# A change to a kernel

A Trainium2 kernel in raw Bass. Each change is traced through the code before it is run; then its result is given, and at the end why.

## The inputs

From the reference program:

~~~python
kernel_name = 'mk_sandwich_d1_jaxref_r8_7fdab2'
_drawn_inputs = setup_inputs
def setup_inputs(seed: int=0):
    np.random.seed(seed)
    _w = jnp.asarray
    def _L0_attn_setup():
        import jax, jax.numpy as jnp
        import numpy as np
        B, T, C, R = (8, 128, 128, 64)
        EPS = 1e-05
        key = jax.random.key(seed)
        ks = jax.random.split(key, 8)
        x = jax.random.normal(ks[0], (B, T, C), dtype=jnp.float32)
        W_attn = jax.random.normal(ks[1], (3 * C, C), dtype=jnp.float32) * 0.02
        W_proj = jax.random.normal(ks[2], (C, C), dtype=jnp.float32) * 0.02
        lora_attn_A = jax.random.normal(ks[3], (C, R), dtype=jnp.float32) * 0.02
        lora_attn_B = jax.random.normal(ks[4], (R, 3 * C), dtype=jnp.float32) * 0.02
        lora_proj_A = jax.random.normal(ks[5], (C, R), dtype=jnp.float32) * 0.02
        lora_proj_B = jax.random.normal(ks[6], (R, C), dtype=jnp.float32) * 0.02
        bn_gamma = jnp.ones((3 * C,), dtype=jnp.float32)
        bn_beta = jnp.zeros((3 * C,), dtype=jnp.float32)
        return {'x': x, 'W_attn': W_attn, 'W_proj': W_proj, 'lora_attn_A': lora_attn_A, 'lora_attn_B': lora_attn_B, 'lora_proj_A': lora_proj_A, 'lora_proj_B': lora_proj_B, 'bn_gamma': bn_gamma, 'bn_beta': bn_beta}
    _L0_attn_in = _L0_attn_setup()
    def _L0_ffn_setup():
        import jax, jax.numpy as jnp
        import numpy as np
        E = 16
        F_C = 2.0
        D = 128
        I = 4 * D
        IS = 2 * D
        B, S = (4, 128)
        key = jax.random.key(seed)
        ks = jax.random.split(key, 8)
        w = 0.02
        return {'hidden_states': jax.random.normal(ks[0], (B, S, D), dtype=jnp.float32), 'gate_w': jax.random.normal(ks[1], (E, D), dtype=jnp.float32) * w, 'Wg': jax.random.normal(ks[2], (E, I, D), dtype=jnp.float32) * w, 'Wu': jax.random.normal(ks[3], (E, I, D), dtype=jnp.float32) * w, 'Wd': jax.random.normal(ks[4], (E, D, I), dtype=jnp.float32) * w, 'Sg': jax.random.normal(ks[5], (IS, D), dtype=jnp.float32) * w, 'Su': jax.random.normal(ks[6], (IS, D), dtype=jnp.float32) * w, 'Sd': jax.random.normal(ks[7], (D, IS), dtype=jnp.float32) * w}
    _L0_ffn_in = _L0_ffn_setup()
    _d = {'L0_attn_x': _L0_attn_in['x'], 'L0_attn_W_attn': _L0_attn_in['W_attn'], 'L0_attn_W_proj': _L0_attn_in['W_proj'], 'L0_attn_lora_attn_A': _L0_attn_in['lora_attn_A'], 'L0_attn_lora_attn_B': _L0_attn_in['lora_attn_B'], 'L0_attn_lora_proj_A': _L0_attn_in['lora_proj_A'], 'L0_attn_lora_proj_B': _L0_attn_in['lora_proj_B'], 'L0_attn_bn_gamma': _L0_attn_in['bn_gamma'], 'L0_attn_bn_beta': _L0_attn_in['bn_beta'], 'L0_ffn_gate_w': _L0_ffn_in['gate_w'], 'L0_ffn_Wg': _L0_ffn_in['Wg'], 'L0_ffn_Wu': _L0_ffn_in['Wu'], 'L0_ffn_Wd': _L0_ffn_in['Wd'], 'L0_ffn_Sg': _L0_ffn_in['Sg'], 'L0_ffn_Su': _L0_ffn_in['Su'], 'L0_ffn_Sd': _L0_ffn_in['Sd']}
    _x0 = _d['L0_attn_x']
    _d['L0_attn_x'] = jax.random.normal(jax.random.fold_in(jax.random.key(seed), 1), (16, 256, 128), dtype=_x0.dtype)
    del _x0
    return _d
def setup_inputs(seed=0):
    import zlib
    import numpy as np
    out = dict(_drawn_inputs(seed))
    spreads = {'L0_attn_bn_gamma': (1.0, 0.2), 'L0_attn_bn_beta': (0.0, 0.1)}
    factors = {}
    for name, (base, spread) in spreads.items():
        noise = np.random.default_rng([zlib.crc32(name.encode()), seed]).standard_normal(out[name].shape)
        drawn = base * np.exp(spread * noise) if base else spread * noise
        out[name] = jnp.asarray(drawn.astype(out[name].dtype))
    for name, factor in factors.items():
        out[name] = (out[name] * factor).astype(out[name].dtype)
    return out
~~~

## The kernel

This version passes the check below. Parts that the changes do not touch are left out, as marked.

~~~python
from contextlib import ExitStack
import concourse.bass as bass
from concourse import mybir
F32 = mybir.dt.float32
BF16 = mybir.dt.bfloat16
F16 = mybir.dt.float16
I32 = mybir.dt.int32
ALU = mybir.AluOpType
ACT = mybir.ActivationFunctionType
AX = mybir.AxisListType.X
P = 128
EPS = 1e-5
MASKED = -1.0e30
ds = bass.ds
def pipeline(eng, body, steps, lo, hi, turn=2):
    for n in range(lo):
        body(n // turn, n % turn)
    with eng.Fori(lo // turn, hi // turn) as h:
        for k in range(turn):
            body(h, k)
    for n in range(hi, steps):
        body(n // turn, n % turn)
def stage(h, k, behind, count, turn=2):
    n = turn * h + k - behind
    if isinstance(n, int) and not 0 <= n < count:
        return None
    return n, h + (k - behind) // turn, (k - behind) % turn
def need(eng, semaphore, value):
    if not isinstance(value, int) or value > 0:
        eng.wait_ge(semaphore, value)
def build(nc, x, low_rank_in, attn_w_in, ffn_w_in, w_experts, out):
    TOK = x.shape[0]
    D = x.shape[1]
    NT = TOK // P
    B = TOK // 256
    R = low_rank_in.shape[0]
    E = w_experts.shape[0]
    CAP = TOK * 2 // E
    NS = CAP // P
    IC = w_experts.shape[2] // (3 * P)
    GU = 2 * IC * P
    SC = (ffn_w_in.shape[1] - E) // (3 * P)
    NG = TOK // 512
    NCH = TOK // P
    ROW = D + E
    DIGITS = 15
    FOUR_BIT = 21
    LEFT = (2 * DIGITS - 2 - FOUR_BIT) // 2 + 1
    UPPER = DIGITS - 8
    SIGNED = 3
    UP64 = 2.0 ** 64
    SCALE = float(D) ** -0.5
    W_UP = 64.0
    XB, OB, AHEAD = 4, 4, 4
    assert D == P and CAP == 512 and E * 8 == P and NCH * E == 512 and NG * 2 == DIGITS + 1
    table = nc.dram_tensor("token_table", [TOK, ROW], F32, kind="Internal").ap()
    SHARES = ((0, 1), (2, 3), (4, 5), (6, 7), (8, 9), (10,), (11,), (12,), (14,), (13, 15))
    NPL = len(SHARES)
    planes = [nc.dram_tensor(f"ffn_plane{m}", [TOK, D], F32, kind="Internal").ap() for m in range(NPL)]
    def plane_of(n):
        return [m for m in range(NPL) if n in SHARES[m]][0]
    def opens(n):
        return n == SHARES[plane_of(n)][0]
    def written_before(n):
        share = SHARES[plane_of(n)]
        return share[share.index(n) - 1]
    def closing(m):
        return SHARES[m][-1]
    with ExitStack() as ctx:
        def sb(name, shape, dt=F32):
            return ctx.enter_context(nc.sbuf_tensor(name, shape, dt))
        def sem(name):
            return ctx.enter_context(nc.semaphore(name))
        bank = [ctx.enter_context(nc.psum_tensor(f"bank{i}", [P, 512], F32)) for i in range(8)]
        x_sb = sb("x_sb", [P, NT, D])
        xT = sb("xT", [P, TOK])
        ident = sb("ident", [P, P])
        ident16 = sb("ident16", [P, P], BF16)
        causal = sb("causal", [P, 384], BF16)
        ones16 = sb("ones16", [P, P], F16)
        before = sb("before", [P, P], F16)
        differ = sb("differ", [P, P], F16)
        shift = sb("shift", [P, P], F16)
        same_expert = sb("same_expert", [P, P])
        neg_half = sb("neg_half", [P, 8])
        slot_row = sb("slot_row", [P, CAP], F16)
        slot_col = sb("slot_col", [P, NS, 32])
        scan_keep = sb("scan_keep", [P, E, 32])
        digits = sb("digits", [P, DIGITS + 1, 4], I32)
        digit_shift = sb("digit_shift", [P, DIGITS + 1, 4], I32)
        digit_clamped = sb("digit_clamped", [P, DIGITS + 1, 4], I32)
        digit_bits = sb("digit_bits", [P, DIGITS + 1, 4], I32)
        digit_flip = sb("digit_flip", [P, DIGITS, 4], I32)
        place_shift = sb("place_shift", [P, 2, DIGITS, 4], I32)
        four = sb("four", [P, DIGITS, 4])
        four_bits = sb("four_bits", [P, DIGITS, 4], I32)
        minus_one = sb("minus_one", [P, DIGITS + 1], I32)
        least_count = sb("least_count", [P, 2, 7])
        low_rank = sb("low_rank", [R, 6 * P])
        aat, ab = low_rank[:, 0:P], low_rank[:, P:4 * P]
        pat, pb = low_rank[:, 4 * P:5 * P], low_rank[:, 5 * P:6 * P]
        attn_w = sb("attn_w", [P, 4 * D + 6])
        wa, wp = attn_w[:, 0:3 * D], attn_w[:, 3 * D:4 * D]
        gamma, beta = attn_w[:, 4 * D:4 * D + 3], attn_w[:, 4 * D + 3:4 * D + 6]
        wm_raw = sb("wm_raw", [P, 3 * D])
        wmT = sb("wmT", [P, 3 * D])
        wn = sb("wn", [P, 3, D])
        wmp = sb("wmp", [P, D])
        wmpT = sb("wmpT", [P, D])
        p2T = sb("p2T", [P, D])
        gram = sb("gram", [P, D + 1])
        wgram = sb("wgram", [P, 3 * D])
        bn = sb("bn", [P, 8, 3])
        wns = sb("wns", [P, 3, D])
        bv_wide = sb("bv_wide", [P, P])
        mix = sb("mix", [P, D])
        mix_bias = sb("mix_bias", [P, 1])
        p2T_raw = sb("p2T_raw", [P, D])
        p2T_mean = sb("p2T_mean", [P, 1])
        outw = sb("outw", [P, 2, D])
        ones = sb("ones", [P, P])
        xn = sb("xn", [P, NG, 4, D + 1])
# ... lines 123 to 199 left out
        w_down = sb("w_down", [P, 2, IC * P])
        xg = sb("xg", [P, XB, NS, ROW])
        weight = sb("weight", [P, E, NS])
        xgT_hi = sb("xgT_hi", [P, 2, CAP], F16)
        xgT_lo = sb("xgT_lo", [P, 2, CAP], F16)
        gelu = sb("gelu", [P, 2, CAP])
        hid = sb("hid", [P, 2, IC, CAP])
        eo = sb("eo", [P, OB, NS, D])
        attn_loaded = sem("attn_loaded")
        ffn_loaded = sem("ffn_loaded")
# ... lines 210 to 276 left out
        zeroed = sem("zeroed")
        plane_loaded = [[sem(f"plane_loaded{i}_{seg}") for seg in range(4)] for i in range(2)]
        plane_added = sem("plane_added")
        late_loaded = [sem(f"late_loaded{seg}") for seg in range(4)]
        place_step = sem("place_step")
        places_ready = sem("places_ready")
# ... lines 283 to 292 left out
        idx_step = sem("idx_step")
        gathered = [sem(f"gathered{i}") for i in range(XB)]
        xg_turned = sem("xg_turned")
        xgT_hi_ready = sem("xgT_hi_ready")
# ... lines 297 to 305 left out
        eo_scaled = sem("eo_scaled")
        scattered = [sem(f"scattered{i}") for i in range(OB)]
        sum_loaded = [sem(f"sum_loaded{i}") for i in range(4)]
        fin_step = sem("fin_step")
# ... lines 310 to 316 left out
        PER_MAX, PER_IDX = 2, 3
        PLACES = 4
        EARLY_ZEROS = 2
        FIRST, PER = 12, 3
        SOFT = ((0, 3 * NT // 4), (3 * NT // 4, NT))
        SOFT_STEP = B + 1
        ON_VECTOR = B - 3
        A_STEPS, A_LO, A_HI = B + 7, 8, B - 2
        def expert(n):
            return n if 0 <= n < E else None
        x_v = x.rearrange("(t q) d -> q t d", q=P)
        out_v = out.rearrange("(t q) d -> q t d", q=P)
# ... lines 329 to 331 left out
        TAIL = NPL - 3
# ... lines 333 to 336 left out
        LAST = ((0, 4), (4, 12), (12, 20), (20, 28), (28, 32))
        LAST_LOADS = ((0, 4), (4, 12), (12, 20), (20, 32))
        ON_POOL = (0, 2, 3, 6, 7, 10)
        KEPT = 3
# ... lines 341 to 345 left out
        OUT_BANK = (5, 7, 5, 7, 1, 2, 3, 4)
        def quarters_of(step):
            mine = [((step - 3) // 4, (step - 3) % 4)] if 3 <= step < 3 + 4 * KEPT else []
            return mine + ([(KEPT, step - 13)] if step in (13, 14) else [])
        def normed(g, i, width):
            return xn[:, ds(g, 1), i, 0:width].rearrange("p a d -> p (a d)")
        block = ctx.enter_context(nc.Block())
        @block.sync
        def _(sp):
            for g in range(NG):
                if g >= 4:
                    sp.wait_ge(x_loaded[g % 4], 16 * (g // 4))
                sp.dma_start(x_sb[:, 4 * g:4 * g + 4, :], x_v[:, 4 * g:4 * g + 4, :]).then_inc(x_loaded[g % 4], 16)
            for e in range(2):
                sp.dma_start(w_gu[:, e, :], w_experts[e, :, 0:GU]).then_inc(gu_loaded[e], 16)
            for e in range(2):
                sp.dma_start(w_down[:, e, :], w_experts[e, :, GU:]).then_inc(down_loaded[e], 16)
            def zero(m, lo, hi):
                rows = planes[m].rearrange("(q r) d -> q (r d)", q=P).rearrange("q (b n) -> q b n", n=1024)
                sp.dma_start(rows[:, lo:hi, :], zeros.unsqueeze(1).to_broadcast([P, hi - lo, 1024])).then_inc(zeroed, 16)
            sp.wait_ge(zeros_set, 1)
            for m in range(EARLY_ZEROS):
                for b in range(2):
                    zero(m, 2 * b, 2 * b + 2)
            def load_now(n, k):
                need(sp, vals_done, n - 1)
                sp.dma_start(xT_now[:, k, :], xT[:, ds(256 * n, 256)]).then_inc(xT_now_loaded[k], 16)
            def body(h, k):
                if s := stage(h, k, -1, B):
                    load_now(s[0], s[2])
                if s := stage(h, k, 4, B):
                    n, _, kk = s
                    sp.wait_ge(xr_ready, n + 1)
                    sp.dma_start(table_v[:, ds(2 * n, 2), 0:D], xr[:, kk, :, :]).then_inc(xr_stored[kk], 16)
                if s := stage(h, k, 5, B):
                    n, _, kk = s
                    sp.wait_ge(xrT_ready, n + 1)
                    sp.dma_start(xT[:, ds(256 * n, 256)], xrT[:, kk, :]).then_inc(xrT_kept[kk], 16)
            sp.wait_ge(xT_ready, NG)
            load_now(0, 0)
            pipeline(sp, body, A_STEPS, A_LO, A_HI)
            for p in range(2):
                sp.wait_ge(soft_dve[p], 5)
            sp.dma_start(table_v[:, :, D:ROW], score[:, :, :]).then_inc(score_stored, 16)
            sp.wait_ge(score_stored, 16)
            sp.dma_start(chunked[:, :, :],
                         table.rearrange("(p j) r -> p j r", j=32)[:, :, D:ROW]).then_inc(chunks_loaded, 16)
            for m in range(EARLY_ZEROS, NPL):
                for b in range(2):
                    zero(m, 2 * b, 2 * b + 2)
            def load_plane(m):
                n, k = closing(m), m % 2
                sp.wait_ge(scattered[n % OB], 16 * NS * (n // OB + 1))
                for seg in range(4):
                    t = slice(8 * seg, 8 * seg + 8)
                    if m == TAIL + 1:
                        sp.dma_start(late_place[seg], planes_v[m][:, t, :]).then_inc(late_loaded[seg], 16)
                        continue
                    if m >= 2:
                        sp.wait_ge(plane_added, 4 * (m - 2) + seg + 1)
                    sp.dma_start(arrived[k][:, t, :], planes_v[m][:, t, :]).then_inc(plane_loaded[k][seg], 16)
            for e in range(2, E + 1):
                if e < E:
                    sp.wait_ge(gu_hi_ready, e - 1)
                    sp.wait_ge(gu_lo_ready, e - 1)
                    sp.dma_start(w_gu[:, e % 2, :], w_experts[e, :, 0:GU]).then_inc(gu_loaded[e % 2], 16)
                if e > 2:
                    sp.wait_ge(eo_done, e - 2)
                    sp.dma_start(w_down[:, (e - 1) % 2, :], w_experts[e - 1, :, GU:]).then_inc(down_loaded[(e - 1) % 2], 16)
                for m in range(TAIL + 1):
                    if e == closing(m) + 6:
                        load_plane(m)
            for m in range(TAIL + 1):
                if closing(m) + 6 > E:
                    load_plane(m)
            sp.wait_ge(gu_hi_ready, E)
            sp.wait_ge(gu_lo_ready, E)
            sp.wait_ge(xg_turned, E)
            sp.wait_ge(kept, E)
            load_plane(TAIL + 1)
            sp.wait_ge(scattered[(E - 1) % OB], 16 * NS * (E // OB))
            for i, (lo, hi) in enumerate(LAST_LOADS):
                sp.dma_start(last_place[:, lo:hi, :], planes_v[NPL - 1][:, lo:hi, :]).then_inc(sum_loaded[i], 16)
            for g in range(NG):
                on_pool = sum(p < 2 * g + 2 for p in ON_POOL)
                sp.wait_ge(fin_ready_pool, on_pool)
                need(sp, fin_ready_dve, 2 * g + 2 - on_pool)
                sp.dma_start(out_v[:, 4 * g:4 * g + 4, :], x_sb[:, 4 * g:4 * g + 4, :]).then_inc(stored, 16)
            sp.wait_ge(stored, 16 * NG)
        @block.gpsimd
        def _(pool):
            done = [0]
            def step(ins):
                done[0] += 1
                ins.then_inc(consts_step, 1)
                pool.wait_ge(consts_step, done[0])
            def diagonal(tile, value, base, fill_where=ALU.not_equal):
                return nc.gpsimd.affine_select(out=tile, in_=tile, compare_op=fill_where, fill=value, base=base,
                                               pattern=[[-1, tile.shape[-1]]], channel_multiplier=1)
            step(nc.gpsimd.memset(neg_half[:], -0.5))
            step(nc.gpsimd.memset(ident[:], 0.0))
            step(diagonal(ident[:, :], 1.0, 0))
            step(nc.gpsimd.tensor_copy(ident16[:], ident[:]))
            step(nc.gpsimd.memset(causal[:], 0.0))
            for lo in (0, 256):
                step(nc.gpsimd.affine_select(out=causal[:, lo:lo + P], in_=causal[:, lo:lo + P], compare_op=ALU.is_ge,
                                             fill=-MASKED, base=0, pattern=[[-1, P]], channel_multiplier=1))
            step(nc.gpsimd.memset(ones16[:], 1.0))
            nc.gpsimd.memset(ones[:], 1.0).then_inc(consts_ready, 1)
            def first(h, k):
                if s := stage(h, k, 0, NG):
                    g = s[0]
                    pool.wait_ge(ln1_var, g + 1)
                    need(pool, ln1_done_act, 2 * (g - 1))
                    nc.gpsimd.tensor_tensor(rstd[:, k, :], veps[:, k, :], neg_half[:, 0:4],
                                            ALU.pow).then_inc(ln1_rstd, 1)
            pipeline(pool, first, NG, 2, NG)
            pool.wait_ge(fold_dve, 6)
            nc.gpsimd.tensor_tensor(bn[:, 4, :], bn[:, 3, :], neg_half[:, 0:3], ALU.pow).then_inc(fold_pow, 1)
            step(nc.gpsimd.affine_select(out=before[:, :], in_=ones16[:, :], compare_op=ALU.is_gt, fill=0.0, base=0,
                                         pattern=[[1, P]], channel_multiplier=-1))
            step(nc.gpsimd.memset(shift[:], 0.0))
            step(diagonal(shift[:, :], 1.0, 1))
            step(nc.gpsimd.memset(differ[:], 0.0))
            step(diagonal(differ[:, :], 1.0, 0))
            step(diagonal(differ[:, :], -1.0, 1))
            step(nc.gpsimd.memset(same_expert[:], 0.0))
            for off in range(-(P // E) + 1, P // E):
                step(diagonal(same_expert[:, :], 1.0, E * off))
            step(nc.gpsimd.iota(digits[:], pattern=[[0, DIGITS + 1], [1, 4]], base=1, channel_multiplier=0))
            step(nc.gpsimd.iota(digit_shift[:], pattern=[[-2, DIGITS + 1], [0, 4]], base=2 * DIGITS - 2,
                                channel_multiplier=0))
            step(nc.gpsimd.iota(place_shift[:, 0, :, :], pattern=[[-2, DIGITS], [0, 4]], base=2 * DIGITS - 2 - FOUR_BIT,
                                channel_multiplier=0))
            step(nc.gpsimd.iota(place_shift[:, 1, :, :], pattern=[[2, DIGITS], [0, 4]], base=FOUR_BIT - 2 * DIGITS + 2,
                                channel_multiplier=0))
            step(nc.gpsimd.memset(four[:], 4.0))
            step(nc.gpsimd.iota(minus_one[:], pattern=[[0, DIGITS + 1]], base=-1, channel_multiplier=0))
            step(nc.gpsimd.memset(least_count[:], float(CAP)))
# ... lines 485 to 534 left out
            def gather(n):
                k = n % XB
                pool.wait_ge(idx_step, PER_IDX * (n + 1))
                if n >= XB:
                    pool.wait_ge(xg_turned, n - XB + 1)
                    pool.wait_ge(kept, n - XB + 1)
                pool.sem_inc(pool_waited, 1)
                for t in range(NS):
                    nc.gpsimd.indirect_dma_start(
                        out=xg[:, k, t, :], out_offset=None, in_=table[:, :],
                        in_offset=bass.IndirectOffsetOnAxis(ap=idx[:, n, t:t + 1], axis=0)).then_inc(gathered[k], 16)
            def scatter(n):
                k = n % OB
                if n == 0:
                    pool.wait_ge(zeroed, 32 * NPL)
                if n % PLACES == 0:
                    pool.wait_ge(places_ready, n // PLACES + 1)
                if not opens(n):
                    w = written_before(n)
                    pool.wait_ge(scattered[w % OB], 16 * NS * (w // OB + 1))
                if n < E - 1:
                    pool.wait_ge(eo_scaled, n + 1)
                pool.sem_inc(pool_waited, 1)
                for t in range(NS):
                    if n == E - 1:
                        pool.wait_ge(tail_scaled, t + 1)
                    nc.gpsimd.indirect_dma_start(
                        out=planes[plane_of(n)][:, :],
                        out_offset=bass.IndirectOffsetOnAxis(ap=place[:, n, t:t + 1], axis=0),
                        in_=eo[:, k, t, :], in_offset=None,
                        compute_op=ALU.bypass if opens(n) else ALU.add).then_inc(scattered[k], 16)
            for b in range(2):
                pool.wait_ge(xr_stored[b], 16 * (B // 2))
            pool.wait_ge(score_stored, 16)
            for n in range(AHEAD):
                gather(n)
            for n in range(E):
                if n + AHEAD < E:
                    gather(n + AHEAD)
                scatter(n)
            def last_shift(n):
                lo, hi = LAST[n]
                pool.wait_ge(fin_var, n + 1)
                nc.gpsimd.tensor_tensor(fin_rstd[:, lo:hi], fin_veps[:, lo:hi], neg_half[:, 0:hi - lo],
                                        ALU.pow).then_inc(fin_pow, 1)
                nc.gpsimd.tensor_scalar(fin_minus[:, lo:hi], fin_mv[:, lo:hi, 0], -1.0, None, ALU.mult).then_inc(fin_pow, 1)
                pool.wait_ge(fin_pow, 2 * n + 2)
                nc.gpsimd.tensor_tensor(fin_less[:, lo:hi], fin_minus[:, lo:hi], fin_rstd[:, lo:hi],
                                        ALU.mult).then_inc(fin_shift, 1)
            def last_adds(n):
                lo, hi = LAST[n]
                for p in range(lo // 2, hi // 2):
                    if p in ON_POOL:
                        pool.wait_ge(fin_normed, 2 * p + 2)
                        t = slice(2 * p, 2 * p + 2)
                        nc.gpsimd.tensor_tensor(x_sb[:, t, :], x_sb[:, t, :], hsum[:, t, :],
                                                ALU.add).then_inc(fin_ready_pool, 1)
# ... lines 592 to 596 left out
        def _(pe):
            pe.wait_ge(consts_ready, 1)
            def prepare(part):
# ... lines 600 to 605 left out
                elif part == 1:
# ... lines 607 to 611 left out
                    nc.tensor.transpose(bank[6][:, 0:P], wmp[:, :], ident[:, :]).then_inc(prep_pe, 1)
                else:
                    pe.wait_ge(prep_act, 4)
                    for j in range(3):
# ... lines 616 to 620 left out
            for g in range(NG):
                pe.wait_ge(ln1_done, 2 * g + 2)
                pe.wait_ge(ln1_done_act, 2 * g + 2)
                if g >= 2:
                    pe.wait_ge(xT_ready, g - 1)
                for part in (("turn", "moments") if g < NG - 1 else ("moments", "turn")):
                    for j in range(4):
                        if part == "turn":
                            last = nc.tensor.transpose(bank[g % 2][:, j * P:(j + 1) * P], xn[:, g, j, 0:D],
                                                       ident[:, :])
                        else:
                            last = nc.tensor.matmul(bank[2][:, 0:D + 1], xn[:, g, j, 0:D], xn[:, g, j, :],
                                                    start=g == 0 and j == 0, stop=g == NG - 1 and j == 3)
# ... lines 634 to 659 left out
            def body(h, k):
# ... lines 661 to 700 left out
                if s := stage(h, k, 5, B):
# ... lines 702 to 704 left out
                    if isinstance(n, int) and n + 6 >= B:
                        pe.wait_ge(z_copied, B)
                    else:
                        pe.wait_ge(z_copied, n + 7)
                    for j in range(2):
                        last = nc.tensor.transpose(bank[0][:, 256 + j * P:256 + (j + 1) * P], xr[:, kk, j, :], ident[:, :])
                    last.then_inc(xr_turned, 1)
                if s := stage(h, k, 6, B):
                    n, _, kk = s
                    pe.wait_ge(xrT_ready, n + 1)
                    if isinstance(n, int) and 2 * n >= SOFT[1][0]:
                        pe.wait_ge(exp_done, 2 * B)
                        logits, m = bank[1], n - SOFT[1][0] // 2
                    else:
                        logits, m = bank[7], n
                    for j in range(2):
# ... lines 721 to 723 left out
            def turn_queries(n):
                need(pe, z_copied, n)
                need(pe, xrT_ready, n - 6)
                nc.tensor.matmul(bank[0][:, 0:256], mix[:, :], xT[:, ds(256 * n, 256)],
                                 start=True, stop=True).then_inc(z_done, 1)
# ... lines 729 to 743 left out
            def out_quarter(g, j):
                pe.wait_ge(sh_hid, SC * (g + 1))
                if j == 0 and 2 <= g <= KEPT:
                    pe.wait_ge(sh_out_copied, g - 1)
                for c in range(SC):
                    last = nc.tensor.matmul(bank[OUT_BANK[g]][:, j * D:(j + 1) * D],
                                            shid_of[g][:, c, j * P:(j + 1) * P], sd[:, c, :],
                                            start=c == 0, stop=c == SC - 1)
                if j == 3:
                    last.then_inc(sh_out_done, 1)
            def out_quarters(g, lo, hi):
                for j in range(lo, hi):
                    out_quarter(g, j)
            def sum_counts(i):
                pe.wait_ge(counted, i + 1)
                if i >= SIGNED:
                    pe.wait_ge(counted_act, i - SIGNED + 1)
                nc.tensor.matmul(bank[6][:, 0:7], same_expert[:, :], count[:, :],
                                 start=True, stop=True).then_inc(counts_summed, 1)
# ... lines 763 to 801 left out
            pe.wait_ge(rank_act, 1)
            def look_up(n):
                pe.wait_ge(started_ready, n + 1)
                if n >= 1:
                    pe.wait_ge(idx_step, PER_IDX * n)
                for t in range(NS):
                    last = nc.tensor.matmul(bank[0][:, t * 33:t * 33 + 33], started[:, n % 2, t * P:(t + 1) * P],
                                            rank_steps[:, n, :], start=True, stop=True)
                last.then_inc(looked_up, 1)
            def turn_tokens(n):
                k = n % XB
                pe.wait_ge(gathered[k], 16 * NS * (n // XB + 1))
                if n >= 1:
                    pe.wait_ge(xgT_lo_ready, n)
                for t in range(NS):
                    last = nc.tensor.transpose(bank[1][:, t * P:(t + 1) * P], xg[:, k, t, 0:D], ident[:, :])
                last.then_inc(xg_turned, 1)
            def product(dst, k, c):
                cols = slice(c * P, (c + 1) * P)
                nc.tensor.matmul(dst, w_gu_hi[:, k, cols], xgT_hi[:, k, :], start=True, stop=False)
                nc.tensor.matmul(dst, w_gu_hi[:, k, cols], xgT_lo[:, k, :], start=False, stop=False)
                return nc.tensor.matmul(dst, w_gu_lo[:, k, cols], xgT_hi[:, k, :], start=False, stop=True)
            def gate_up(n, c):
                if c == 0:
                    pe.wait_ge(gu_lo_ready, n + 1)
                    pe.wait_ge(gu_hi_ready, n + 1)
                    pe.wait_ge(xgT_hi_ready, n + 1)
                    pe.wait_ge(xgT_lo_ready, n + 1)
                need(pe, gelu_done, IC * n + c - 1)
                product(bank[2 + c % 2][:, :], n % 2, c).then_inc(gate_done, 1)
                need(pe, hid_done, IC * n + c - 1)
                product(bank[4 + c % 2][:, :], n % 2, IC + c).then_inc(up_done, 1)
            def down(n):
                k = n % 2
                pe.wait_ge(down_loaded[k], 16 * (n // 2 + 1))
                pe.wait_ge(hid_done, IC * (n + 1))
                need(pe, eo_scaled, n - 1)
                tail = n == E - 1
                for t in range(NS):
                    made = bank[2 + t][:, 0:D] if tail else bank[6 + k][:, t * D:(t + 1) * D]
                    for c in range(IC):
                        last = nc.tensor.matmul(made, hid[:, k, c, t * P:(t + 1) * P],
                                                w_down[:, k, c * P:(c + 1) * P], start=c == 0, stop=c == IC - 1)
                    if tail:
                        last.then_inc(tail_done, 1)
                if not tail:
                    last.then_inc(eo_done, 1)
            look_up(0)
            out_quarters(4, 3, 4)
            look_up(1)
            pe.wait_ge(sh_gelu, SC * NG)
            out_quarters(5, 0, 1)
            look_up(2)
            out_quarters(5, 1, 2)
            look_up(3)
            out_quarters(5, 2, 3)
            look_up(4)
            out_quarters(5, 3, 4)
            pe.wait_ge(sh_up, SC * NG)
            out_quarters(6, 0, 4)
            out_quarters(7, 0, 4)
            pe.wait_ge(sh_out_copied, 5)
            turn_tokens(0)
            pe.wait_ge(sh_out_copied, NG)
            for n in range(E + 1):
                if n < E:
                    gate_up(n, 0)
                if n >= 1:
                    down(n - 1)
                if n < E:
                    gate_up(n, 1)
                if n + 1 < E:
                    turn_tokens(n + 1)
                if n < E:
                    gate_up(n, 2)
                if n + AHEAD + 1 < E:
                    look_up(n + AHEAD + 1)
                if n < E:
                    gate_up(n, 3)
            pe.wait_ge(eo_scaled, E - 1)
            pe.wait_ge(tail_scaled, NS)
            def sum_tail(b):
                if b % 2 == 0:
                    pe.wait_ge(plane_loaded[TAIL % 2][b // 2], 16 * (TAIL // 2 + 1))
                nc.tensor.matmul(bank[b][:, :], ident[:, :], arrived[TAIL % 2][:, 4 * b:4 * b + 4, :],
                                 start=True, stop=False)
            def sum_running(b):
                if b % 2 == 0:
                    pe.wait_ge(plane_added, 4 * (TAIL - 1) + b // 2 + 1)
                nc.tensor.matmul(bank[b][:, :], ident[:, :], hsum[:, 4 * b:4 * b + 4, :], start=False, stop=False)
            def sum_late(b):
                if b % 2 == 0:
                    pe.wait_ge(late_loaded[b // 2], 16)
                nc.tensor.matmul(bank[b][:, :], ident[:, :], late_place[b // 2][:, b % 2 * 4:b % 2 * 4 + 4, :],
                                 start=False, stop=False)
            def sum_last(b):
                for i, (lo, hi) in enumerate(LAST_LOADS):
                    if lo == 4 * b:
                        pe.wait_ge(sum_loaded[i], 16)
                nc.tensor.matmul(bank[b][:, :], ident[:, :], last_place[:, 4 * b:4 * b + 4, :],
                                 start=False, stop=True).then_inc(summed, 1)
            for b in range(8):
                sum_tail(b)
            for b in range(8):
                sum_running(b)
            for b in range(4):
                sum_late(b)
            sum_last(0)
            for b in range(4, 8):
                sum_late(b)
                sum_last(b - 3)
            for b in range(5, 8):
                sum_last(b)
        @block.scalar
        def _(act):
            act.dma_start(low_rank[:, :], low_rank_in).then_inc(attn_loaded, 16)
            act.dma_start(attn_w[:, :], attn_w_in).then_inc(attn_loaded, 16)
            act.dma_start(ffn_w[:, :], ffn_w_in).then_inc(ffn_loaded, 16)
            def prepare(part):
                if part == 0:
                    act.wait_ge(prep_pe, 2)
                    nc.scalar.activation(wm_raw[:, :], bank[3][:, 0:384], ACT.Copy).then_inc(prep_act, 1)
                    nc.scalar.activation(wmp[:, :], bank[4][:, 0:D], ACT.Copy).then_inc(prep_act, 1)
                elif part == 1:
                    act.wait_ge(prep_pe, 4)
                    nc.scalar.activation(wmT[:, :].rearrange("p (r k) -> p k r", k=3),
                                         bank[5][:, 0:384].rearrange("p (k r) -> p k r", k=3),
                                         ACT.Copy).then_inc(prep_act, 1)
                    nc.scalar.activation(wmpT[:, :], bank[6][:, 0:P], ACT.Copy).then_inc(prep_act, 1)
                else:
                    act.wait_ge(prep_pe, 6)
                    nc.scalar.activation(wn[:, :, :], bank[3][:, 0:384].rearrange("p (k r) -> p k r", k=3),
                                         ACT.Copy).then_inc(prep_act, 1)
                    nc.scalar.activation(p2T_raw[:, :], bank[4][:, 0:D], ACT.Copy).then_inc(prep_act, 1)
            def first_norm(h, k):
                if s := stage(h, k, 0, NG):
                    g, _, kk = s
                    act.wait_ge(ln1_shift, g + 1)
                    for i in range(2, 4):
                        nc.scalar.activation(normed(g, i, D), x_sb[:, ds(4 * g + i, 1), :].rearrange("p a d -> p (a d)"),
                                             ACT.Identity, bias=shiftm[:, kk, i:i + 1],
                                             scale=rstd[:, kk, i:i + 1]).then_inc(ln1_done_act, 1)
# ... lines 944 to 987 left out
            def soft_exponents(p):
                act.wait_ge(soft_dve[p], 2)
                lo, hi = SOFT[p]
                nc.scalar.activation(logit[:, lo:hi, :], logit[:, lo:hi, :], ACT.Exp).then_inc(soft_exp[p], 1)
            def copy_queries(n, k):
                act.wait_ge(z_done, n + 1)
                need(act, scores_done, n - 1)
                nc.scalar.activation(zT[:, k, :], bank[0][:, 0:256], ACT.Identity,
                                     bias=mix_bias[:, 0:1]).then_inc(z_copied, 1)
# ... lines 997 to 1004 left out
            def count_signs(i):
                k = i % 2
                act.wait_ge(search_step, FIRST + PER * i)
                nc.scalar.activation(below[:, :], cand[:, k, 3:4].bitcast(F32), ACT.Copy, scale=UP64).then_inc(below_ready, 1)
                act.wait_ge(below_ready, i - SIGNED + 1)
                nc.scalar.activation(signs[:, :], by_expert[:, :], ACT.Sign, bias=below[:, 0:1],
                                     scale=UP64 * (1.0 - 2.0 ** -24), accum_out=count[:, 2:3]).then_inc(counted_act, 1)
            def shared(g):
                for c in range(SC):
                    if SIGNED <= SC * g + c < DIGITS:
                        count_signs(SC * g + c)
                    act.wait_ge(sh_gate_done, SC * g + c + 1)
                    need(act, sh_hid, SC * (g - 1) + c + 1)
                    nc.scalar.activation(sgelu[:, c, :], bank[1 + c][:, :], ACT.Gelu).then_inc(sh_gelu, 1)
                    act.wait_ge(sh_up_done, SC * g + c + 1)
                    nc.scalar.activation(sup[:, c, :], bank[3 + c][:, :], ACT.Copy).then_inc(sh_up, 1)
                    for of, j in quarters_of(SC * g + c - 1):
                        if j == 3:
                            keep_out(of)
            def keep_out(g):
                act.wait_ge(sh_out_done, g + 1)
                nc.scalar.activation(hsum[:, 4 * g:4 * g + 4, :],
                                     bank[OUT_BANK[g]][:, :].rearrange("p (j d) -> p j d", d=D),
                                     ACT.Copy).then_inc(sh_out_copied, 1)
# ... lines 1029 to 1031 left out
            def weights_hi(n):
                k = n % 2
                act.wait_ge(gu_loaded[k], 16 * (n // 2 + 1))
                need(act, up_done, IC * (n - 1))
                nc.scalar.activation(w_gu_hi[:, k, :], w_gu[:, k, :], ACT.Copy, scale=W_UP).then_inc(gu_hi_ready, 1)
            def tokens_hi(n):
                act.wait_ge(xg_turned, n + 1)
                need(act, up_done, IC * (n - 1))
                nc.scalar.activation(xgT_hi[:, n % 2, :], bank[1][:, :], ACT.Copy).then_inc(xgT_hi_ready, 1)
            def gelus(n, c):
                act.wait_ge(gate_done, IC * n + c + 1)
                need(act, hid_done, IC * n + c - 1)
                nc.scalar.activation(gelu[:, c % 2, :], bank[2 + c % 2][:, :], ACT.Gelu,
                                     scale=1.0 / W_UP).then_inc(gelu_done, 1)
# ... lines 1046 to 1068 left out
        def _(dve):
# ... lines 1070 to 1090 left out
            def shift_and_norm(g, k, i):
                if i == 0:
                    dve.wait_ge(ln1_rstd, g + 1)
                    need(dve, ln1_done_act, 2 * (g - 1))
                    nc.vector.scalar_tensor_tensor(out=shiftm[:, k, :], in0=mv[:, k, :, 0], scalar=-1.0,
                                                   in1=rstd[:, k, :], op0=ALU.mult, op1=ALU.mult).then_inc(ln1_shift, 1)
                nc.vector.tensor_scalar(normed(g, i, D), x_sb[:, ds(4 * g + i, 1), :].rearrange("p a d -> p (a d)"),
                                        mv[:, k, i, 0:1], rstd[:, k, i:i + 1], ALU.subtract,
                                        ALU.mult).then_inc(ln1_done, 1)
# ... lines 1100 to 1203 left out
            def soft_less_max(p):
                lo, hi = SOFT[p]
                dve.wait_ge(logits_done, hi // 2)
                lg = bank[(7, 1)[p]][:, 0:(hi - lo) * E].rearrange("p (t e) -> p t e", e=E)
                nc.vector.tensor_reduce(rmax[:, lo:hi], lg, AX, ALU.max).then_inc(soft_dve[p], 1)
                dve.wait_ge(soft_dve[p], 1)
                nc.vector.tensor_tensor(logit[:, lo:hi, :], lg, rmax[:, lo:hi].unsqueeze(2).to_broadcast([P, hi - lo, E]),
                                        ALU.subtract).then_inc(soft_dve[p], 1)
            def soft_sum(p):
                lo, hi = SOFT[p]
                dve.wait_ge(soft_exp[p], 1)
                nc.vector.tensor_reduce(rsum[:, lo:hi], logit[:, lo:hi, :], AX, ALU.add).then_inc(soft_dve[p], 1)
            def soft_scale(p):
                lo, hi = SOFT[p]
                dve.wait_ge(soft_dve[p], 3)
                nc.vector.reciprocal(rinv[:, lo:hi], rsum[:, lo:hi]).then_inc(soft_dve[p], 1)
                dve.wait_ge(soft_dve[p], 4)
                nc.vector.tensor_tensor(score[:, lo:hi, :], logit[:, lo:hi, :],
                                        rinv[:, lo:hi].unsqueeze(2).to_broadcast([P, hi - lo, E]),
                                        ALU.mult).then_inc(soft_dve[p], 1)
# ... lines 1224 to 1262 left out
            def search(i):
                k, side = i % 2, 0 if i < LEFT else 1
                scores = upper if i < UPPER else by_expert
                dve.wait_ge(search_step, FIRST + PER * i)
                for j in range(3 if i < SIGNED else 2):
                    last = nc.vector.tensor_scalar(hits[:, j, :], scores[:, :], cand[:, k, j:j + 1].bitcast(F32), None,
                                                   ALU.is_ge, ALU.add, accum_out=count[:, j:j + 1])
# ... lines 1270 to 1273 left out
                nc.vector.scalar_tensor_tensor(out=enough[:, :], in0=bank[6][:, 0:7], scalar=1.0,
                                               in1=least_count[:, 0 if i < SIGNED else 1, :], op0=ALU.mult, op1=ALU.is_ge,
                                               accum_out=four_plus_digit[:, :]).then_inc(search_step, 1)
                dve.wait_ge(search_step, FIRST + PER * i + 2)
# ... lines 1278 to 1296 left out
                def flat(a):
                    return a[:, :, :].rearrange("p e j -> p (e j)")
# ... lines 1299 to 1319 left out
            def start_slots(n):
                if n >= 2:
                    dve.wait_ge(looked_up, n - 1)
                nc.vector.tensor_scalar(started[:, n % 2, :], slot_row[:, :], first_rank[:, n:n + 1], None,
                                        ALU.is_ge).then_inc(started_ready, 1)
            def index(n):
                dve.wait_ge(looked_up, n + 1)
                lk = bank[0][:, 0:NS * 33].rearrange("p (t j) -> p t j", j=33)
                nc.vector.tensor_tensor(passed[:, :, :], lk[:, :, 0:32], slot_col[:, :, :], ALU.is_le).then_inc(idx_step, 1)
                dve.wait_ge(idx_step, PER_IDX * n + 1)
                nc.vector.tensor_reduce(passed_sum[:, :], passed[:, :, :], AX, ALU.add).then_inc(idx_step, 1)
                dve.wait_ge(idx_step, PER_IDX * n + 2)
                nc.vector.scalar_tensor_tensor(out=idx[:, n, :], in0=lk[:, :, 32], scalar=32.0, in1=passed_sum[:, :],
                                               op0=ALU.mult, op1=ALU.add).then_inc(idx_step, 1)
            def places(b):
                of = slice(PLACES * b, PLACES * (b + 1))
                dve.wait_ge(idx_step, PER_IDX * PLACES * (b + 1))
                nc.vector.tensor_scalar(low_part[:, of, :], idx[:, of, :], P - 1, 5, ALU.bitwise_and,
                                        ALU.logical_shift_left).then_inc(place_step, 1)
                dve.wait_ge(place_step, b + 1)
                nc.vector.scalar_tensor_tensor(out=place[:, of, :], in0=idx[:, of, :], scalar=7, in1=low_part[:, of, :],
                                               op0=ALU.logical_shift_right, op1=ALU.bitwise_or).then_inc(places_ready, 1)
            def add_plane(m, seg):
                dve.wait_ge(plane_loaded[m % 2][seg], 16 * (m // 2 + 1))
                if m >= 1:
                    dve.wait_ge(plane_added, 4 * (m - 1) + seg + 1)
                for t in (slice(8 * seg, 8 * seg + 4), slice(8 * seg + 4, 8 * seg + 8)):
                    last = nc.vector.tensor_tensor(hsum[:, t, :], hsum[:, t, :], arrived[m % 2][:, t, :], ALU.add)
                last.then_inc(plane_added, 1)
            def keep_scores(n):
                dve.wait_ge(gathered[n % XB], 16 * NS * (n // XB + 1))
                nc.vector.tensor_scalar(weight[:, n, :].unsqueeze(2), xg[:, n % XB, :, D + n:D + n + 1], 1.0 / W_UP, None,
                                        ALU.mult).then_inc(kept, 1)
            def weights_lo(n):
                k = n % 2
                dve.wait_ge(gu_hi_ready, n + 1)
                need(dve, up_done, IC * (n - 1))
                for cols in (slice(0, GU // 2), slice(GU // 2, GU)):
                    last = nc.vector.scalar_tensor_tensor(out=w_gu_lo[:, k, cols], in0=w_gu[:, k, cols], scalar=W_UP,
                                                          in1=w_gu_hi[:, k, cols], op0=ALU.mult, op1=ALU.subtract)
                last.then_inc(gu_lo_ready, 1)
            def tokens_lo(n):
                k = n % 2
                dve.wait_ge(xgT_hi_ready, n + 1)
                need(dve, up_done, IC * (n - 1))
                nc.vector.tensor_tensor(xgT_lo[:, k, :], bank[1][:, :], xgT_hi[:, k, :],
                                        ALU.subtract).then_inc(xgT_lo_ready, 1)
            def scale_out(n):
                k = n % OB
                if n >= OB:
                    dve.wait_ge(scattered[k], 16 * NS * (n // OB))
                dve.wait_ge(kept, n + 1)
                if n == E - 1:
                    for t in range(NS):
                        dve.wait_ge(tail_done, t + 1)
                        nc.vector.tensor_scalar(eo[:, k, t, :], bank[2 + t][:, 0:D],
                                                weight[:, n, t:t + 1], None, ALU.mult).then_inc(tail_scaled, 1)
                    return
                dve.wait_ge(eo_done, n + 1)
                nc.vector.tensor_tensor(eo[:, k, :, :], bank[6 + n % 2][:, :].rearrange("p (t d) -> p t d", d=D),
                                        weight[:, n, :].unsqueeze(2).to_broadcast([P, NS, D]),
                                        ALU.mult).then_inc(eo_scaled, 1)
            def hidden(n, c):
                if c == 0:
                    need(dve, eo_done, n - 1)
                dve.wait_ge(gelu_done, IC * n + c + 1)
                dve.wait_ge(up_done, IC * n + c + 1)
                nc.vector.tensor_tensor(hid[:, n % 2, c, :], gelu[:, c % 2, :], bank[4 + c % 2][:, :],
                                        ALU.mult).then_inc(hid_done, 1)
            for n in range(2):
                start_slots(n)
            for n in range(AHEAD + 1):
                index(n)
                if n + 2 < AHEAD + 1:
                    start_slots(n + 2)
            places(0)
            weights_lo(0)
            tokens_lo(0)
            keep_scores(0)
            ADDS = {}
            for m in range(TAIL):
                for seg in range(4):
                    at = E if m == TAIL - 1 else closing(m) + 4 + (seg + 2) // 4
                    ADDS.setdefault(at, []).append((m, seg))
            dve.wait_ge(zeroed, 32 * NPL)
            dve.wait_ge(sh_out_copied, NG)
            for n in range(E + 1):
                later = n + AHEAD + 1
                adds = ADDS.get(n, ())
                if n < E:
                    hidden(n, 0)
                if later < E:
                    start_slots(later)
                if n + 1 < E:
                    weights_lo(n + 1)
                if n >= 1:
                    scale_out(n - 1)
                if n < E:
                    hidden(n, 1)
                if n + 1 < E:
                    tokens_lo(n + 1)
                    keep_scores(n + 1)
                if n < E:
                    hidden(n, 2)
                if n == E - 1:
                    hidden(n, 3)
                for m, seg in adds:
                    if seg >= 2 and n < E:
                        add_plane(m, seg)
                if n < E - 1:
                    hidden(n, 3)
                if later < E:
                    index(later)
                    if later % PLACES == PLACES - 1:
                        places(later // PLACES)
                for m, seg in adds:
                    if seg < 2 or n == E:
                        add_plane(m, seg)
            def last_stats(n):
                lo, hi = LAST[n]
                for i in range(lo, hi):
                    if i % 4 == 0:
                        dve.wait_ge(summed, i // 4 + 1)
                    nc.vector.bn_stats(fin_stat[:, i, :], bank[i // 4][:, i % 4 * D:i % 4 * D + D]).then_inc(fin_step, 1)
            def last_var(n):
                lo, hi = LAST[n]
                dve.wait_ge(fin_step, lo + hi)
                for i in range(lo, hi):
                    nc.vector.bn_aggr(fin_mv[:, i, :], fin_stat[:, i, :]).then_inc(fin_step, 1)
                dve.wait_ge(fin_step, 2 * hi)
                nc.vector.tensor_scalar(fin_veps[:, lo:hi], fin_mv[:, lo:hi, 1], EPS, None, ALU.add).then_inc(fin_var, 1)
            def last_add(n):
                lo, hi = LAST[n]
                for p in range(lo // 2, hi // 2):
                    if p not in ON_POOL:
                        dve.wait_ge(fin_normed, 2 * p + 2)
                        t = slice(2 * p, 2 * p + 2)
                        nc.vector.tensor_tensor(x_sb[:, t, :], x_sb[:, t, :], hsum[:, t, :],
                                                ALU.add).then_inc(fin_ready_dve, 1)
            for n in range(len(LAST)):
                last_stats(n)
                last_var(n)
                if n >= 2:
                    last_add(n - 2)
            for n in range(len(LAST) - 2, len(LAST)):
                last_add(n)
def kernel(**inputs):
    import numpy as np
    import concourse.bacc as bacc
    from concourse.bass_utils import run_bass_kernel_spmd
    a = {k: np.asarray(v) for k, v in inputs.items()}
    x = a["L0_attn_x"]
    wg, wu, wd = a["L0_ffn_Wg"], a["L0_ffn_Wu"], a["L0_ffn_Wd"]
# ... lines 1473 to 1486 left out
    args = {k: nc.dram_tensor(f"in_{k}", v.shape, mybir.dt.from_np(v.dtype), kind="ExternalInput").ap()
            for k, v in arrays.items()}
    out = nc.dram_tensor("out", (x.shape[0] * x.shape[1], d), F32, kind="ExternalOutput").ap()
# ... lines 1490 to 1493 left out
~~~

## The check

Each version is built for the chip and then run in the instruction-level simulator with its race detector on. The run must end, and the outputs must be finite and agree with the reference within bounds. A version can fail by a data race, a semaphore race, a deadlock, NaN or inf, wrong values, a read of memory that it has not written, or a refusal by the build. The simulator fills memory that was never written with NaN and refuses most reads of bytes that still belong to an earlier tile.

## Change 1, to the kernel above

~~~diff
--- before.py
+++ after.py
@@ -51,10 +51,11 @@
     UP64 = 2.0 ** 64
     SCALE = float(D) ** -0.5
     W_UP = 64.0
-    XB, OB, AHEAD = 4, 4, 4
+    XB, OB, AHEAD, LOOKED = 5, 4, 5, 5
     assert D == P and CAP == 512 and E * 8 == P and NCH * E == 512 and NG * 2 == DIGITS + 1
     table = nc.dram_tensor("token_table", [TOK, ROW], F32, kind="Internal").ap()
-    SHARES = ((0, 1), (2, 3), (4, 5), (6, 7), (8, 9), (10,), (11,), (12,), (14,), (13, 15))
+    SHARES = ((0, 1), (2, 3), (4, 5), (6,), (7,), (8, 9), (10, 11), (12,), (14,), (13, 15))
+    LAG = 5
     NPL = len(SHARES)
     planes = [nc.dram_tensor(f"ffn_plane{m}", [TOK, D], F32, kind="Internal").ap() for m in range(NPL)]
     def plane_of(n):
@@ -413,10 +414,10 @@
                     sp.wait_ge(eo_done, e - 2)
                     sp.dma_start(w_down[:, (e - 1) % 2, :], w_experts[e - 1, :, GU:]).then_inc(down_loaded[(e - 1) % 2], 16)
                 for m in range(TAIL + 1):
-                    if e == closing(m) + 6:
+                    if e == closing(m) + LAG + 2:
                         load_plane(m)
             for m in range(TAIL + 1):
-                if closing(m) + 6 > E:
+                if closing(m) + LAG + 2 > E:
                     load_plane(m)
             sp.wait_ge(gu_hi_ready, E)
             sp.wait_ge(gu_lo_ready, E)
@@ -874,8 +875,8 @@
                     turn_tokens(n + 1)
                 if n < E:
                     gate_up(n, 2)
-                if n + AHEAD + 1 < E:
-                    look_up(n + AHEAD + 1)
+                if n + LOOKED < E:
+                    look_up(n + LOOKED)
                 if n < E:
                     gate_up(n, 3)
             pe.wait_ge(eo_scaled, E - 1)
@@ -1388,9 +1389,9 @@
                                         ALU.mult).then_inc(hid_done, 1)
             for n in range(2):
                 start_slots(n)
-            for n in range(AHEAD + 1):
+            for n in range(LOOKED):
                 index(n)
-                if n + 2 < AHEAD + 1:
+                if n + 2 < LOOKED:
                     start_slots(n + 2)
             places(0)
             weights_lo(0)
@@ -1399,12 +1400,12 @@
             ADDS = {}
             for m in range(TAIL):
                 for seg in range(4):
-                    at = E if m == TAIL - 1 else closing(m) + 4 + (seg + 2) // 4
+                    at = E if m == TAIL - 1 else closing(m) + LAG + (seg + 2) // 4
                     ADDS.setdefault(at, []).append((m, seg))
             dve.wait_ge(zeroed, 32 * NPL)
             dve.wait_ge(sh_out_copied, NG)
             for n in range(E + 1):
-                later = n + AHEAD + 1
+                later = n + LOOKED
                 adds = ADDS.get(n, ())
                 if n < E:
                     hidden(n, 0)
~~~

### Trace

1. The diff, hunk by hunk.
 - Constants: `XB` and `AHEAD` go from 4 to 5, and `LOOKED = 5` is new. `xg` becomes [P, 5, 4, 144] and `gathered` has five semaphores.
 - `SHARES` splits (6, 7) into two planes and joins 10 and 11. `LAG = 5` is new.
 - SP: `load_plane(m)` moves from e = closing+6 to closing+7 (`arrived`, `plane_loaded`).
 - PE: `look_up(n + LOOKED)`.
 - DVE prefix: `index` and `start_slots` are bounded by `LOOKED`.
 - DVE: `ADDS` uses `LAG`, and `later = n + LOOKED`.

2. Numbers: TOK = 4096, E = 16, NS = 4, OB = 4. The new `SHARES` still has ten tuples, so NPL = 10 and TAIL = 7. Experts 0 to 15 each occur once. Closings are 1, 3, 5, 6, 7, 9, 11, 12, 14, 15. Planes 7, 8 and 9 are as before, so the tail sums name the same planes.

3. Does the look-up pipeline shift? The old bound was AHEAD+1 = 5 and the new one is LOOKED = 5. The PE prefix still calls `look_up(0)` to `look_up(4)`, the DVE prefix still indexes 0 to 4, and the loops still handle n+5. `started` and bank 0 keep their order. `places(later // PLACES)` runs at later = 7, 11, 15, which is n = 2, 6, 10. Nothing moves here.

4. Ring of `xg`. `gather(n)` writes slot n % 5. Gathers 0 to 4 need idx_step 3 to 15, all from the DVE prefix. `gather(5)` takes slot 0 after `pool.wait_ge(xg_turned, n - XB + 1)` = 1 and kept ≥ 1, so `turn_tokens(0)` and `keep_scores(0)` have both read it. `gather(15)` waits for 11 of each, meaning token block 10, also in slot 0. Both consumers wait on `gathered[n % XB]` at 64*(n//5+1). For n = 7 that is slot 2, value 128; for n = 15 it is slot 0, value 256. Could two gathers on one semaphore overlap? Block n+5 is issued only after the readers of block n passed their full count, so no. This respects the Trainium skill's DMA page, under which only the full count means that the data has landed.

5. Does moving the gathers earlier close a cycle on the Pool queue? `gather(n+5)` now precedes `scatter(n)` and waits for `index(n+5)`, at the end of DVE trip n. `scatter(n)` needs `eo_scaled` n+1, produced in DVE trip n+1. What must DVE have before `index(n+5)`? At n = 8 it needs `scale_out(7)`, which waits for `scatter(3)`, and that sits behind `gather(8)`, whose index was made in trip 3. It also needs `tokens_lo(9)`, so `gather(9)`, queued after `scatter(3)`, with its index from trip 4. All of these are earlier trips. At n = 0, `index(5)` needs `looked_up` 6. PE issues `look_up(5)` in its trip 0 after `turn_tokens(1)`, and gather 1 is in the prefix. `gather(5)` therefore proceeds, then `scatter(0)`. At n = 10, `gather(15)` needs index 15 from trip 10. From n = 11 no gathers remain. The question closes.

6. Joined plane 6. `scatter(10)` opens with bypass; `scatter(11)` adds. Its wait is `pool.wait_ge(scattered[w % OB], 16 * NS * (w // OB + 1))` with w = 10: scattered[2] ≥ 192. Scatters 2, 6, 10 give exactly 192. The add therefore starts after the bypass write has landed, as the DMA page requires for accumulation. Expert 7 now opens plane 4 alone, over zeros, behind `zeroed` ≥ 320. The zero loops write 2*NPL pieces, which give that 320.

7. Order of the adds. `ADDS` gives, for segs 0–1 / 2–3: m0 6/7, m1 8/9, m2 10/11, m3 11/12, m4 12/13, m5 14/15, and m6 all at 16. Trip 11 could misorder m2 and m3. Within it, segs ≥ 2 run first, giving m2 s2, s3 (plane_added 11, 12), and m3 s0, s1 come at the end (13, 14). Trip 12 has m3 s2, s3 (15, 16), then m4 s0, s1 (17, 18). The counter thus stays in (m, seg) order, and waits such as plane_added ≥ 9 for (3, 0) mean the right add.

8. Loads on SP. They come at e = 8, 10, 12, 13, 14, 16 for m = 0 to 5. `closing(m) + LAG + 2 > E` holds for m = 6 (18) and m = 7 (19) only, so every plane is loaded once. Reuse of `arrived`: m = 3 waits for plane_added 5 to 8, the adds of m1, finished in trip 9. m = 4 waits for 9 to 12 (trip 11), m = 5 for 13 to 16 (trip 12), m = 6 for 17 to 20 (trip 13), m = 7 for 21 to 24 (trip 15). Each buffer is read before it is overwritten.

9. Can SP block a load that DVE needs? DVE trip 11 adds (3, 0), loaded at e = 13 after gu_hi_ready and gu_lo_ready ≥ 12 and eo_done ≥ 11. `weights_lo(12)` ran earlier in trip 11, so gu_lo_ready is 13. eo_done 11 is `down(10)`, in PE trip 11, whose `hid_done` came in DVE trip 10. At e = 14, SP waits for plane_added 12, reached in trip 11; expert 14's `w_gu` was issued before that wait. Expert 15's `w_gu` at e = 15 serves `weights_lo(15)` in trip 14. Trip 14 adds (5, 0), loaded at e = 16 after eo_done 14, whose `hidden(13, 3)` belongs to trip 13, and scattered[1] ≥ 192 for closing 9. Scatter 9 needs `eo_scaled` 10 from trip 10, and gather 14 before it needs index 14 from trip 9. Trip 16 adds m6 after `scatter(11)`, whose scaling is in trip 12. No cycle forms.

10. Scatter counts read by `load_plane`: m3 uses scattered[2] ≥ 128 (scatters 2, 6), m4 scattered[3] ≥ 128 (3, 7), m6 scattered[3] ≥ 192 (3, 7, 11). Can scatter 10 help reach m3's 128 before 6 has landed? `scale_out(10)` waits scattered[2] ≥ 128 before producing the data that scatter 10 waits for. The ambiguity is closed.

11. Tail. `sum_tail` waits plane_loaded[1] ≥ 64; planes 1, 3, 5, 7 each add 16. `sum_running` waits plane_added 25 to 28, from m6. Both agree. DVE produces 28 adds.

12. Space and views: `xg` grows by 4*144*4 = 2304 bytes per partition. The full total and the definition of `late_place` lie in left-out lines. SP's printed waits on `xg_turned` and `kept` at E cover `xg` if it is reused there. `pool_waited` has no printed waiter, and its declaration is left out. No new kind of operand appears.

13. Weighing: the riskiest new access is `scatter(11)` adding into rows just written by `scatter(10)`, closed by the wait on scattered[2] ≥ 192. Next is `arrived` reuse in the now adjacent plane loads, closed by the plane_added waits. No fault was found; the remaining risk is the unseen allocation and unseen waits. The forecast is a pass.

Verdict before the run: it passes the check (chance of passing: 90 in 100).

### Result

The version passed the check.

## Why change 1 passed

A near version deadlocked:

~~~text
DeadlockException: Deadlock detected!
simulate(): machine quiescent with 18 timeline(s) still parked — deadlock:
  core 0 I-2184: parked on SemWait { wait: SyncWait { sync_type: semaphore, id: 202, ant_name: Some("gu_lo_ready"), wait_mode: sem_ge_imm, wait_value: Some(1), wait_reg: None }, receive_overhead_ns: 12 }
  core 0 I-224: parked on SemWait { wait: SyncWait { sync_type: semaphore, id: 202, ant_name: Some("gu_lo_ready"), wait_mode: sem_ge_imm, wait_value: Some(1), wait_reg: None }, receive_overhead_ns: 0 }
[cut]
~~~

From that version to this one:

~~~diff
--- before.py
+++ after.py
@@ -52,5 +52,5 @@
     SCALE = float(D) ** -0.5
     W_UP = 64.0
-    XB, OB, AHEAD = 5, 4, 5
+    XB, OB, AHEAD, LOOKED = 5, 4, 5, 5
     assert D == P and CAP == 512 and E * 8 == P and NCH * E == 512 and NG * 2 == DIGITS + 1
     table = nc.dram_tensor("token_table", [TOK, ROW], F32, kind="Internal").ap()
@@ -876,6 +876,6 @@
                 if n < E:
                     gate_up(n, 2)
-                if n + AHEAD + 1 < E:
-                    look_up(n + AHEAD + 1)
+                if n + LOOKED < E:
+                    look_up(n + LOOKED)
                 if n < E:
                     gate_up(n, 3)
@@ -1390,7 +1390,7 @@
             for n in range(2):
                 start_slots(n)
-            for n in range(AHEAD + 1):
+            for n in range(LOOKED):
                 index(n)
-                if n + 2 < AHEAD + 1:
+                if n + 2 < LOOKED:
                     start_slots(n + 2)
             places(0)
@@ -1406,5 +1406,5 @@
             dve.wait_ge(sh_out_copied, NG)
             for n in range(E + 1):
-                later = n + AHEAD + 1
+                later = n + LOOKED
                 adds = ADDS.get(n, ())
                 if n < E:
~~~

Raising `AHEAD` to 5 could most easily break the look-up chain, whose bounds were written `AHEAD + 1`. PE's prefix is fixed: it issues `look_up(0)` to `look_up(4)`. The DVE must therefore index exactly 0 to 4 before its loop, and PE's loop must continue at 5. `LOOKED = 5` keeps both: `for n in range(LOOKED)` and `look_up(n + LOOKED)`.

In the near version, DVE's prefix ran `range(AHEAD + 1)`, up to `index(5)`, which waits for `looked_up` 6. PE's prefix gives 5 and its loop would start at `look_up(6)`, so `look_up(5)` is issued nowhere. The DVE stops there, before `weights_lo(0)`, and `gu_lo_ready` stays 0. `gate_up(0, 0)` on PE and SP's wait at e = 2 both ask for 1. Those are likely the two parked waits; the cut message does not show the DVE's own wait. The rule comes from the code: a wait needs its increment issued by an instruction that can be reached.

The deeper gather ring holds because `gather(n)` waits `xg_turned` and `kept` at `n - XB + 1`. The joined plane holds because `scatter(11)` waits scattered[2] ≥ 192 before it adds.

On a chip. No chip run of this version is shown, and a pass in the simulator leaves that open.

The trace in hindsight. Step 3 decided the point that the near version broke: five look-ups in PE's prefix, five indexes in DVE's, and n+5 in both loops. Step 5 followed `index(5)` to `look_up(5)` in PE trip 0, the very instruction missing there. The recounts agree: waits of 64, 128 and 192 on `scattered`, adds in order up to 28, loads at e = 8, 10, 12, 13, 14 and 16. Step 13 ranked `scatter(11)` as the riskiest access rather than the look-up count, though that count was closed. Step 12 rested on left-out lines for the space total, `late_place` and `pool_waited`; the pass settles those for this checker.

To carry over. When a prefetch depth is raised, check each bound derived from it on every engine against a hand-unrolled prefix, and find the issuing instruction for every count that the consumer's prefix waits for.
